# A change to a kernel

A Trainium2 kernel in raw Bass. Each change is traced through the code before it is run; then its result is given, and at the end why.

## The inputs

From the reference program:

~~~python
kernel_name = 'mk_macaron_d1_jaxref_r4_4f53df'
_drawn_inputs = setup_inputs
def setup_inputs(seed: int=0):
    np.random.seed(seed)
    _w = jnp.asarray
    def _L0_attn_setup():
        import jax, jax.numpy as jnp
        import numpy as np
        B, S, D, H, R = (8, 256, 256, 8, 32)
        DH = D // H
        def _lowrank(xh, U, V, b):
            t = jnp.einsum('bshd,hrd->bshr', xh, V)
            return jnp.einsum('bshr,hdr->bshd', t, U) + b
        key = jax.random.key(seed)
        ks = jax.random.split(key, 10)
        p = lambda k, shape: jax.random.normal(k, shape, dtype=jnp.float32) * 0.02
        return {'x': jax.random.normal(ks[0], (B, S, D), dtype=jnp.float32), 'Uq': p(ks[1], (H, DH, R)), 'Vq': p(ks[2], (H, R, DH)), 'bq': p(ks[3], (H, DH)), 'Uk': p(ks[4], (H, DH, R)), 'Vk': p(ks[5], (H, R, DH)), 'bk': p(ks[6], (H, DH)), 'Uv': p(ks[7], (H, DH, R)), 'Vv': p(ks[8], (H, R, DH)), 'bv': p(ks[9], (H, DH))}
    _L0_attn_in = _L0_attn_setup()
    def _L0_ffn_setup():
        import math
        import jax, jax.numpy as jnp
        import numpy as np
        B, T, D = (4, 1024, 256)
        H = 16
        HD = D // H
        CAP = int(1024 * 0.125)
        DFF = int(D * 4 * 2 / 3)
        EPS = 1e-06
        def rmsnorm(x, g):
            return x * jax.lax.rsqrt(jnp.mean(x * x, axis=-1, keepdims=True) + EPS) * g
        key = jax.random.key(seed)
        ks = jax.random.split(key, 9)
        s = lambda k, shape: jax.random.normal(k, shape, jnp.float32) * 0.02
        return {'x': jax.random.normal(ks[0], (B, T, D), jnp.float32), 'w_router': s(ks[1], (D,)), 'W_qkv': s(ks[2], (3 * D, D)), 'W_out': s(ks[3], (D, D)), 'g1': jnp.ones((D,), jnp.float32), 'g2': jnp.ones((D,), jnp.float32), 'W1': s(ks[4], (DFF, D)), 'W2': s(ks[5], (DFF, D)), 'W3': s(ks[6], (D, DFF))}
    _L0_ffn_in = _L0_ffn_setup()
    _d = {'L0_attn_x': _L0_attn_in['x'], 'L0_attn_Uq': _L0_attn_in['Uq'], 'L0_attn_Vq': _L0_attn_in['Vq'], 'L0_attn_bq': _L0_attn_in['bq'], 'L0_attn_Uk': _L0_attn_in['Uk'], 'L0_attn_Vk': _L0_attn_in['Vk'], 'L0_attn_bk': _L0_attn_in['bk'], 'L0_attn_Uv': _L0_attn_in['Uv'], 'L0_attn_Vv': _L0_attn_in['Vv'], 'L0_attn_bv': _L0_attn_in['bv'], 'L0_ffn_w_router': _L0_ffn_in['w_router'], 'L0_ffn_W_qkv': _L0_ffn_in['W_qkv'], 'L0_ffn_W_out': _L0_ffn_in['W_out'], 'L0_ffn_g1': _L0_ffn_in['g1'], 'L0_ffn_g2': _L0_ffn_in['g2'], 'L0_ffn_W1': _L0_ffn_in['W1'], 'L0_ffn_W2': _L0_ffn_in['W2'], 'L0_ffn_W3': _L0_ffn_in['W3']}
    _x0 = _d['L0_attn_x']
    _d['L0_attn_x'] = jax.random.normal(jax.random.fold_in(jax.random.key(seed), 1), (8, 2048, 256), dtype=_x0.dtype)
    del _x0
    return _d
def setup_inputs(seed=0):
    import zlib
    import numpy as np
    out = dict(_drawn_inputs(seed))
    spreads = {'L0_ffn_g1': (1.0, 0.6), 'L0_ffn_g2': (1.0, 0.6)}
    factors = {'L0_attn_Uq': 8.0,
     'L0_attn_Vq': 8.0,
     'L0_attn_bq': 8.0,
     'L0_attn_Uk': 8.0,
     'L0_attn_Vk': 8.0,
     'L0_attn_Uv': 8.0,
     'L0_attn_Vv': 8.0,
     'L0_attn_bv': 4.111,
     'L0_ffn_w_router': 8.0,
     'L0_ffn_W_qkv': 8.0,
     'L0_ffn_W_out': 8.0,
     'L0_ffn_W1': 8.0,
     'L0_ffn_W2': 8.0,
     'L0_ffn_W3': 8.0}
    for name, (base, spread) in spreads.items():
        noise = np.random.default_rng([zlib.crc32(name.encode()), seed]).standard_normal(out[name].shape)
        drawn = base * np.exp(spread * noise) if base else spread * noise
        out[name] = jnp.asarray(drawn.astype(out[name].dtype))
    for name, factor in factors.items():
        out[name] = (out[name] * factor).astype(out[name].dtype)
    return out
~~~

## The kernel

This version passes the check below. Parts that the changes do not touch are left out, as marked.

~~~python
from contextlib import ExitStack, contextmanager
import concourse.bass as bass
from concourse import mybir
P = 128
F32 = mybir.dt.float32
F32R = mybir.dt.float32r
U32 = mybir.dt.uint32
I32 = mybir.dt.int32
ALU = mybir.AluOpType
ACT = mybir.ActivationFunctionType
AX = mybir.AxisListType
B, S, D = 8, 2048, 256
T = S // P
H, DH = 8, 32
HG = P // DH
NG = H // HG
# ... lines 17 to 38 left out
def score_pass(nc, tag, x, add, w_router, y, scores):
# ... lines 40 to 45 left out
    with ExitStack() as ctx:
        used = ctx.enter_context(cleared_semaphores(nc))
        def sb(name, shape, dt=F32):
            return ctx.enter_context(nc.sbuf_tensor(f"{tag}_{name}", shape, dt))
# ... lines 50 to 159 left out
        def _(act):
# ... lines 161 to 176 left out
            act.dma_start(scores, sT[:]).then_inc(s_out, 16)
# ... lines 178 to 185 left out
def pick_tokens(nc, tag, scores, picked):
# ... lines 187 to 189 left out
    with ExitStack() as ctx:
        used = ctx.enter_context(cleared_semaphores(nc))
        def sb(name, shape, dt=F32):
            return ctx.enter_context(nc.sbuf_tensor(f"{tag}_{name}", shape, dt))
# ... lines 194 to 212 left out
        before = sb("before", [P, 2, Q])
# ... lines 214 to 234 left out
        def _(sp):
            sp.dma_start(sc[:], scores.rearrange("(q t) p -> q (t p)", q=Q)).then_inc(loaded, 16)
# ... lines 237 to 313 left out
def routed_ffn(nc, tag, x, add, picked, w_qkvT, w_outT, g1, g2, w1T, w2T, w3T, y):
# ... lines 315 to 317 left out
    NC = D // P
# ... lines 319 to 321 left out
    with ExitStack() as ctx:
        used = ctx.enter_context(cleared_semaphores(nc))
        def sb(name, shape, dt=F32):
            return ctx.enter_context(nc.sbuf_tensor(f"{tag}_{name}", shape, dt))
# ... lines 326 to 390 left out
        exp_done = sem("exp_done")
# ... lines 392 to 482 left out
        def _(dve):
# ... lines 484 to 522 left out
            for i in range(ROUNDS):
# ... lines 524 to 542 left out
                def normalize(s):
                    dve.wait_ge(exp_done, at(s))
# ... lines 545 to 600 left out
        def _(act):
# ... lines 602 to 616 left out
            for i in range(ROUNDS):
# ... lines 618 to 631 left out
                for s in range(NB):
# ... lines 633 to 636 left out
                    last.then_inc(exp_done, 1)
                for s in range(NB):
                    for half in range(2):
                        act.wait_ge(probs_turned, (i * NB + s) * 2 + half + 1)
                        if s >= 2 and half == 0:
                            act.wait_ge(pv_done, at(s - 2))
                        nc.scalar.copy(attT[:, s % 2, half * GH:(half + 1) * GH].rearrange("p (b h) t -> p b (h t)", b=2),
# ... lines 644 to 677 left out
        def _(pe):
            pe.wait_ge(weights_in, WEIGHTS)
            pe.wait_ge(consts, 6)
            for i in range(ROUNDS):
# ... lines 682 to 718 left out
                for s in range(NB):
                    pe.wait_ge(dve_probs_done, at(s))
                    pe.wait_ge(pool_probs_done, at(s))
                    for half in range(2):
                        if s > 0 or half > 0:
                            pe.wait_ge(probsT_copied, (i * NB + s) * 2 + half)
                        for j in range(GH):
                            last = nc.tensor.transpose(ps[:, BANK_PT + j // 4, (j % 4) * P:(j % 4 + 1) * P],
                                                       att[:, s, half * GH + j, :], ident[:])
                        last.then_inc(probs_turned, 1)
                    for half in range(2):
                        pe.wait_ge(probsT_copied, (i * NB + s) * 2 + half + 1)
                        if s >= 2 and half == 0:
                            pe.wait_ge(oT_done, at(s - 2))
                        for j in (0, 2, 4, 6, 1, 3, 5, 7):
                            h = half * GH + j
                            pair = j // 2
                            base = (half * 2 + j % 2) * P
                            ch = half * P + pair * 2 * FD
# ... lines 738 to 784 left out
def project(nc, tag, x, lowrank, biases, v_bias, qk, v_dram):
    with ExitStack() as ctx:
        used = ctx.enter_context(cleared_semaphores(nc))
        def sb(name, shape, dt=F32):
            return ctx.enter_context(nc.sbuf_tensor(f"{tag}_{name}", shape, dt))
# ... lines 790 to 795 left out
        facV = sb("facV", [P, 3, NG, P])
        facU = sb("facU", [P, 3, NG, P])
        w = sb("w", [P, 3, NG, P])
        bias = sb("bias", [P, 2, NG])
# ... lines 800 to 805 left out
        xT = sb("xT", [P, 2, NG, TQ * P])
        hi = sb("hi", [P, 2, 2 * NG, TQ * P], F32R)
        lo = sb("lo", [P, 2, 2 * NG, TQ * P], F32R)
        v = sb("v", [P, 2, TQ, D])
        pT = ctx.enter_context(nc.psum_tensor(f"{tag}_pT", [P, NG, 512], F32))
        pqk = ctx.enter_context(nc.psum_tensor(f"{tag}_pqk", [P, 2 * NG, 512], F32))
        pv = ctx.enter_context(nc.psum_tensor(f"{tag}_pv", [P, 2, 512], F32))
# ... lines 813 to 844 left out
        def _(sp):
            sp.wait_ge(zeroed, 2)
            for n, (u, vt) in enumerate(lowrank):
                for h in range(H):
                    r = (h % HG) * DH
                    sp.dma_start(facV[r:r + DH, n, h // HG, r:r + DH], vt[h]).then_inc(factors_in, 16)
                    sp.dma_start(facU[r:r + DH, n, h // HG, r:r + DH], u[h]).then_inc(factors_in, 16)
# ... lines 852 to 881 left out
        def _(dve):
# ... lines 883 to 886 left out
            nc.vector.tensor_copy(w[:, 2].rearrange("p g c -> p (g c)"), pT[:, 1, 0:NG * P]).then_inc(w_copied, 1)
# ... lines 888 to 918 left out
            def pair(i, last_pair=False):
                for k in range(2):
                    b = i * 2 + k
                    for n in range(NQ):
# ... lines 923 to 930 left out
                        for m in range(2 * NG):
                            dve.wait_ge(hi_done, at * 4 + m + 1)
                            nc.vector.scalar_tensor_tensor(
                                lo[:, n % 2, m], pqk[:, m, :], bias[:, m // NG, m % NG:m % NG + 1],
                                hi[:, n % 2, m].bitcast(F32), ALU.add, ALU.subtract).then_inc(lo_done, 1)
                        dve.wait_ge(v_done, at + 1)
                        for m in range(2):
                            nc.vector.tensor_tensor(v[:, n % 2, 2 * m:2 * m + 2, :],
                                                    pv[:, m, :].rearrange("p (t d) -> p t d", t=2),
# ... lines 940 to 948 left out
            with dve.Fori(0, B // 2 - 1) as i:
                pair(i)
            pair(B // 2 - 1, last_pair=True)
        @block.scalar
        def _(act):
            act.wait_ge(factors_in, FACTORS)
            def roots(b, k):
                act.wait_ge(var_ready, b + 1)
                nc.scalar.activation(sm[:, k, 4, :], sm[:, k, 3, :], ACT.Sqrt).then_inc(std_ready, 1)
            def normal(b, k, n):
                if n == 0:
                    act.wait_ge(affine_ready, b + 1)
                for t in range(n * TQ, (n + 1) * TQ):
                    nc.scalar.activation(xb[:, k, t, :], xb[:, k, t, :], ACT.Identity,
                                         scale=sm[:, k, 6, t:t + 1], bias=sm[:, k, 7, t:t + 1]).then_inc(xh_done, 1)
            roots(0, 0)
            normal(0, 0, 0)
            def pair(i, last_pair=False):
                for k in range(2):
                    b = i * 2 + k
                    for n in range(NQ):
                        at = b * NQ + n
                        act.wait_ge(turned, at + 1)
                        for g in range(NG):
                            nc.scalar.copy(xT[:, n % 2, g, :], pT[:, g, :]).then_inc(xT_copied, 1)
                        if n + 1 < NQ:
                            normal(b, k, n + 1)
                        elif k == 0 or not last_pair:
                            normal(b + 1, 1 - k, 0)
                        act.wait_ge(hi_out[n % 2], b * 32 + (n // 2) * 16)
                        for m in range(2 * NG):
                            act.wait_ge(qk_done, at * 4 + m + 1)
                            nc.scalar.activation(hi[:, n % 2, m], pqk[:, m, :], ACT.Identity,
                                                 bias=bias[:, m // NG, m % NG:m % NG + 1]).then_inc(hi_done, 1)
                        if n == 2 and (k == 0 or not last_pair):
                            roots(b + 1, 1 - k)
            with act.Fori(0, B // 2 - 1) as i:
                pair(i)
            pair(B // 2 - 1, last_pair=True)
        @block.tensor
        def _(pe):
            pe.wait_ge(consts, 2)
            pe.wait_ge(factors_in, FACTORS)
            for n in range(3):
                for g in range(NG):
                    at = (n * NG + g) * P
                    last = nc.tensor.matmul(pT[:, at // 512, at % 512:at % 512 + P], facV[:, n, g, :],
                                            facU[:, n, g, :], start=True, stop=True)
            last.then_inc(w_done, 1)
            pe.wait_ge(w_copied, 2)
            def turn(b, k, n):
                for t in range(TQ):
                    if t == 0 or n == 0:
                        pe.wait_ge(xh_done, b * T + n * TQ + TQ)
                    for g in range(NG):
                        last = nc.tensor.transpose(pT[:, g, t * P:(t + 1) * P],
                                                   xb[:, k, n * TQ + t, g * P:(g + 1) * P], ident[:])
                last.then_inc(turned, 1)
            turn(0, 0, 0)
            def pair(i, last_pair=False):
                for k in range(2):
                    b = i * 2 + k
                    for n in range(NQ):
                        at = b * NQ + n
                        pe.wait_ge(xT_copied, at * NG + NG)
                        for m in range(2 * NG):
                            pe.wait_ge(lo_done, (at - 1) * 4 + m + 1) if n > 0 else pe.wait_ge(lo_done, at * 4)
                            nc.tensor.matmul(pqk[:, m, :], w[:, m // NG, m % NG, :], xT[:, n % 2, m % NG, :],
                                             start=True, stop=True).then_inc(qk_done, 1)
                        if n + 1 < NQ:
                            turn(b, k, n + 1)
                        elif k == 0 or not last_pair:
                            turn(b + 1, 1 - k, 0)
                        pe.wait_ge(v_copied, at * 2)
                        for t in range(TQ):
                            for g in range(NG):
                                last = nc.tensor.matmul(pv[:, t // 2, (t % 2) * D + g * P:(t % 2) * D + (g + 1) * P],
                                                        xT[:, n % 2, g, t * P:(t + 1) * P], w[:, 2, g, :],
                                                        start=True, stop=True)
                        last.then_inc(v_done, 1)
# ... lines 1029 to 1041 stand in the diff
    NC = S // P
    QT = UQ // P
    TILES = NC * HG
    PAIRS = TILES // 2
    BU = NG * NU
    STACK = 3 * DH
    RING = 8
    NQB = 4
    PER_CYC = TILES // NCYC
    SCALE = float(DH) ** -0.5
    pool_chunks = [c for c in range(NC) if c not in RAW_CHUNKS]
    ADDS = len(pool_chunks) - 1
    def adds_through(c):
        return max(pool_chunks.index(c), 1)
    with ExitStack() as ctx:
        used = ctx.enter_context(cleared_semaphores(nc))
        def sb(name, shape, dt=F32):
            return ctx.enter_context(nc.sbuf_tensor(f"{tag}_{name}", shape, dt))
        def psum(name, shape):
            return ctx.enter_context(nc.psum_tensor(f"{tag}_{name}", shape, F32))
        def sem(name):
            handle = nc.alloc_semaphore(f"{tag}_{name}")
            used.append(handle)
            return handle
        qs = sb("qs", [STACK + 1, NQB, HG, UQ], F32R)
        ks = sb("ks", [STACK + 1, NG, HG, S], F32R)
        v = sb("v", [P, NG, NC, P])
        probs = sb("probs", [P, RING, HG, UQ])
        pool_sum = sb("pool_sum", [P, 2, HG, UQ])
        part_max = sb("part_max", [P, HG * QT, 2])
        neg_max = sb("neg_max", [P, HG * QT])
        max_row = sb("max_row", [HG * QT, P], F32R)
        ones = sb("ones", [P, P])
        ident = sb("ident", [P, P])
        oT = sb("oT", [P, UQ])
        zT = sb("zT", [P, UQ])
        rz = sb("rz", [P, QT, HG])
        o = sb("o", [P, 2, QT, HG, DH])
        ps_max = psum("ps_max", [P, 2, 2, 512])
        ps_s = psum("ps_s", [P, 2, UQ])
        ps_acc = psum("ps_acc", [P, UQ])
        ps_misc = psum("ps_misc", [P, 512])
        consts = sem("consts")
        ones_row = sem("ones_row")
        q_in = [sem(f"q_in{n}") for n in range(NQB)]
        k_in = [sem(f"k_in{n}") for n in range(NG)]
        v_in = [sem(f"v_in{n}") for n in range(NG)]
        load_turn = sem("load_turn")
        max_scores = sem("max_scores")
        part_max_done = sem("part_max_done")
        neg_max_done = sem("neg_max_done")
        max_turned = sem("max_turned")
        max_row_done = sem("max_row_done")
        max_in = sem("max_in")
        scores = sem("scores")
        exp_done = sem("exp_done")
        pv_done = sem("pv_done")
        pool_added = sem("pool_added")
        z_done = sem("z_done")
        oT_done = sem("oT_done")
        zT_done = sem("zT_done")
        z_turned = sem("z_turned")
        rz_done = sem("rz_done")
        o_turned = sem("o_turned")
        o_done = sem("o_done")
        o_out = [sem(f"o_out{n}") for n in range(2)]
        block = ctx.enter_context(nc.Block())
        @block.sync
        def _(sp):
            def load_q(b, un):
                g, u, k = un // NU, un % NU, un % NQB
                src = qk[bass.ds(b, 1)].rearrange("a part g (h d) s -> part g d (a h) s", h=HG)
                cols = slice(u * UQ, (u + 1) * UQ)
                for r, part in enumerate((0, 1, 0)):
                    sp.dma_start(qs[r * DH:(r + 1) * DH, k].bitcast(F32), src[part, g, :, :, cols]
                                 ).then_inc(q_in[k], 16)
            def load_kv(b, g):
                src = qk[bass.ds(b, 1)].rearrange("a part g (h d) s -> part g d (a h) s", h=HG)
                for r, part in enumerate((0, 0, 1)):
                    sp.dma_start(ks[r * DH:(r + 1) * DH, g].bitcast(F32), src[part, NG + g]).then_inc(k_in[g], 16)
                sp.dma_start(v[:, g], v_dram[bass.ds(b * S, S), g * P:(g + 1) * P]
                             .rearrange("(c p) d -> p c d", p=P)).then_inc(v_in[g], 16)
            def row_of_max(unit, un):
                sp.wait_ge(max_row_done, unit + 1)
                sp.dma_start(qs[STACK:STACK + 1, un % NQB].bitcast(F32).rearrange("a h (t q) -> a (h t) q", q=P),
                             max_row[:].bitcast(F32)).then_inc(max_in, 16)
            def store(unit, b, un):
                g, u = un // NU, un % NU
# ... lines 1130 to 1138 left out
            row_of_max(0, 0)
            def batch(b, first_batch=False, last=False):
                for un in range(BU):
                    unit = b * BU + un
                    if un + 3 < BU or not last:
                        sp.wait_ge(scores, unit * TILES)
                        sp.sem_inc(load_turn, 1)
                        load_q(b + (un + 3) // BU, (un + 3) % BU)
# ... lines 1147 to 1150 left out
                    if un == NU and not last:
# ... lines 1152 to 1156 left out
                    elif not first_batch:
                        store(unit - 1, b - 1, BU - 1)
                    if un + 1 < BU or not last:
                        row_of_max(unit + 1, un + 1)
                if last:
                    store(b * BU + BU - 1, b, BU - 1)
# ... lines 1163 to 1166 left out
            for k in range(2):
                sp.wait_ge(o_out[k], B * BU // 2 * 16)
        @block.gpsimd
        def _(pool):
# ... lines 1171 to 1175 left out
            for g in range(NG):
                nc.gpsimd.memset(ks[STACK:STACK + 1, g].bitcast(F32), 1.0).then_inc(ones_row, 1)
                pool.wait_ge(ones_row, g + 1)
            def batch(b, first_batch=False):
                for un in range(BU):
                    unit = b * BU + un
                    acc = pool_sum[:, un % 2]
                    for n in range(ADDS):
                        c = pool_chunks[n + 1]
                        pool.wait_ge(exp_done, unit * TILES + c * HG + HG)
# ... lines 1186 to 1197 left out
        def _(dve):
            def part_max_of(unit, m, first_unit=False):
                if m == 0 and not first_unit:
                    dve.wait_ge(neg_max_done, unit)
                dve.wait_ge(max_scores, unit * PAIRS + m + 1)
                nc.vector.reduce_max(part_max[:, m // 2, m % 2:m % 2 + 1], ps_max[:, m % 2], AX.XY
                                     ).then_inc(part_max_done, 1)
                if m == PAIRS - 1:
                    dve.wait_ge(part_max_done, unit * PAIRS + PAIRS)
                    if not first_unit:
                        dve.wait_ge(max_turned, unit)
                    nc.vector.tensor_reduce(neg_max[:], part_max[:], AX.X, ALU.max, negate=True
                                            ).then_inc(neg_max_done, 1)
            for m in range(PAIRS):
                part_max_of(0, m, first_unit=True)
            for m in range(MAX_LEAD):
                part_max_of(1, m)
            def batch(b, first_batch=False, last=False):
                for un in range(BU):
                    unit = b * BU + un
                    carry = un > 0 or not first_batch
                    def invert(prev):
                        dve.wait_ge(z_turned, prev + 1)
                        dve.wait_ge(o_done, prev)
                        nc.vector.reciprocal(rz[:], ps_misc[:].rearrange("p (t h d) -> p t h d", t=QT, h=HG)[:, :, :, 0]
                                             ).then_inc(rz_done, 1)
                    def normalize(prev, un_close):
                        k = (un_close - 1) % BU
                        dve.wait_ge(rz_done, prev + 1)
                        dve.wait_ge(o_turned, prev + 1)
                        if un_close > 2 or not first_batch:
                            dve.wait_ge(o_out[k % 2], (b * (BU // 2) + (un_close - 1) // 2) * 16)
                        nc.vector.tensor_tensor(
                            o[:, k % 2], ps_misc[:].rearrange("p (t h d) -> p t h d", t=QT, h=HG),
                            rz[:].unsqueeze(3).to_broadcast([P, QT, HG, DH]), ALU.mult).then_inc(o_done, 1)
                    for m in range(PAIRS):
                        ahead = un + 1 + (m + MAX_LEAD) // PAIRS
                        if ahead < BU or not last:
                            part_max_of(unit + ahead - un, (m + MAX_LEAD) % PAIRS)
                        if carry and m == TURN_Z_IN * PAIRS // NCYC + 1:
                            invert(unit - 1)
                        if carry and m == TURN_O_IN * PAIRS // NCYC + 1:
                            normalize(unit - 1, un)
                if last:
                    invert(b * BU + BU - 1)
                    normalize(b * BU + BU - 1, BU)
            batch(0, first_batch=True)
            with dve.Fori(1, B - 1) as b:
                batch(b)
            batch(B - 1, last=True)
        @block.scalar
        def _(act):
            def row_of_max(unit, bank, first_unit=False):
                act.wait_ge(max_turned, unit + 1)
                if not first_unit:
                    act.wait_ge(max_in, unit * 16)
                nc.scalar.copy(max_row[:], ps_s[0:HG * QT, bank, 0:P]).then_inc(max_row_done, 1)
            row_of_max(0, 1, first_unit=True)
            def batch(b, first_batch=False, last=False):
                for un in range(BU):
                    unit = b * BU + un
                    carry = un > 0 or not first_batch
                    def free(c):
                        act.wait_ge(pv_done, unit * NC + c - RING + 1)
                        before = 1 if c < RING else 0
                        k = (c - RING) % NC
                        if k in pool_chunks:
                            act.wait_ge(pool_added, (unit - before) * ADDS + adds_through(k))
                    def copy_acc(n):
                        act.wait_ge(pv_done, n * NC)
                        if un > 1 or not first_batch:
                            act.wait_ge(o_turned, n - 1)
                        nc.scalar.copy(oT[:], ps_acc[:]).then_inc(oT_done, 1)
                    def copy_z(n):
                        act.wait_ge(z_done, n)
                        if un > 1 or not first_batch:
                            act.wait_ge(z_turned, n - 1)
                        nc.scalar.copy(zT[:], ps_misc[:]).then_inc(zT_done, 1)
                    for j in range(TILES):
                        c, h = divmod(j, HG)
                        if h == 0 and (carry or c >= RING):
                            free(c)
                        act.wait_ge(scores, unit * TILES + j + 1)
                        nc.scalar.activation(probs[:, c % RING, h], ps_s[:, j % 2], ACT.Exp, scale=SCALE
                                             ).then_inc(exp_done, 1)
                        if carry and j == PER_CYC - 1:
# ... lines 1284 to 1291 stand in the diff
            batch(0, first_batch=True)
            with act.Fori(1, B - 1) as b:
                batch(b)
            batch(B - 1, last=True)
        @block.tensor
        def _(pe):
            def score_for_max(unit, un, m, half, first_unit=False):
                ht, c = m // 2, m % 2 * 2 + half
                h, t = ht // QT, ht % QT
                if half == 0 and (m >= 2 or not first_unit):
                    pe.wait_ge(part_max_done, unit * PAIRS + m - 1)
                last = nc.tensor.matmul(ps_max[:, m % 2, half], qs[0:STACK, un % NQB, h, t * P:(t + 1) * P],
                                        ks[0:STACK, un % BU // NU, h, c * 512:(c + 1) * 512], start=True, stop=True)
                if half == 1:
                    last.then_inc(max_scores, 1)
            def turn_max(unit, bank):
                pe.wait_ge(neg_max_done, unit + 1)
                nc.tensor.transpose(ps_s[0:HG * QT, bank, 0:P], neg_max[:], ident[:]).then_inc(max_turned, 1)
            pe.wait_ge(consts, 2)
            pe.wait_ge(q_in[0], 48)
            pe.wait_ge(k_in[0], 48)
            for m in range(PAIRS):
                for half in range(2):
                    score_for_max(0, 0, m, half, first_unit=True)
            pe.wait_ge(q_in[1], 48)
            turn_max(0, 1)
            for m in range(MAX_LEAD):
                for half in range(2):
                    score_for_max(1, 1, m, half)
            pe.wait_ge(ones_row, NG)
            def batch(b, first_batch=False, last=False):
                for un in range(BU):
                    unit = b * BU + un
# ... lines 1325 to 1331 stand in the diff
                            last = nc.tensor.matmul(ps_acc[h * DH:(h + 1) * DH, :],
                                                    v[:, k // NU, c, h * DH:(h + 1) * DH], probs[:, c % RING, h],
                                                    start=(c == 0), stop=(c == NC - 1))
                        if c in RAW_CHUNKS:
                            if c == RAW_CHUNKS[0] and carry:
                                pe.wait_ge(o_done, n)
                            for h in range(HG):
                                last = nc.tensor.matmul(ps_misc[h * DH:(h + 1) * DH, :], ones[:, 0:DH],
                                                        probs[:, c % RING, h], start=(c == RAW_CHUNKS[0]), stop=False)
                        last.then_inc(pv_done, 1)
                    def close_z(n, k):
                        pe.wait_ge(pool_added, n * ADDS + ADDS)
                        for h in range(HG):
                            last = nc.tensor.matmul(ps_misc[h * DH:(h + 1) * DH, :], ones[:, 0:DH],
                                                    pool_sum[:, k % 2, h], start=False, stop=True)
                        last.then_inc(z_done, 1)
                    def turn_z(n):
                        pe.wait_ge(zT_done, n)
                        for t in range(QT):
                            last = nc.tensor.transpose(ps_misc[:, t * P:(t + 1) * P], zT[:, t * P:(t + 1) * P], ident[:])
                        last.then_inc(z_turned, 1)
                    def turn_o(n):
                        pe.wait_ge(rz_done, n)
                        pe.wait_ge(oT_done, n)
# ... lines 1356 to 1404 stand in the diff
                    turn_o(b * BU + BU)
            batch(0, first_batch=True)
            with pe.Fori(1, B - 1) as b:
                batch(b)
            batch(B - 1, last=True)
def macaron_block(nc, x, qU, qVt, qb, kU, kVt, kb, vU, vVt, vb, w_router, w_qkvT, w_outT, g1, g2, w1T, w2T, w3T,
                  out):
    after_ffn = nc.dram_tensor("after_ffn", [B * S, D], F32).ap()
    attention = nc.dram_tensor("attention", [B * S, D], F32).ap()
    scores = nc.dram_tensor("router_scores", [P, P], F32).ap()
    qk = nc.dram_tensor("qk_parts", [B, 2, 2 * NG, P, S], F32).ap()
    v_dram = nc.dram_tensor("v_tokens", [B * S, D], F32).ap()
    ffn_weights = (w_qkvT, w_outT, g1, g2, w1T, w2T, w3T)
    with nc.sbuf_tensor("picked", [P, B], U32) as picked:
        score_pass(nc, "s1", x, None, w_router, after_ffn, scores)
        pick_tokens(nc, "t1", scores, picked[:])
        routed_ffn(nc, "f1", x, None, picked[:], *ffn_weights, after_ffn)
        project(nc, "pr", after_ffn, [(qU, qVt), (kU, kVt), (vU, vVt)], [qb, kb], vb, qk, v_dram)
        attend(nc, "at", qk, v_dram, attention)
        score_pass(nc, "s2", after_ffn, attention, w_router, out, scores)
        pick_tokens(nc, "t2", scores, picked[:])
        routed_ffn(nc, "f2", after_ffn, attention, picked[:], *ffn_weights, out)
def kernel(L0_attn_x, L0_attn_Uq, L0_attn_Vq, L0_attn_bq, L0_attn_Uk, L0_attn_Vk, L0_attn_bk, L0_attn_Uv, L0_attn_Vv,
           L0_attn_bv, L0_ffn_w_router, L0_ffn_W_qkv, L0_ffn_W_out, L0_ffn_g1, L0_ffn_g2, L0_ffn_W1, L0_ffn_W2,
           L0_ffn_W3):
    import numpy as np
    import concourse.bacc as bacc
    from concourse.bass_utils import run_bass_kernel_spmd
    def columns(a):
        return np.ascontiguousarray(np.asarray(a).reshape(-1, P).T)
    def turned(a):
        return np.ascontiguousarray(np.swapaxes(np.asarray(a), -1, -2))
    arrays = {
        "x": np.ascontiguousarray(np.asarray(L0_attn_x).reshape(B * S, D)),
        "qU": turned(L0_attn_Uq), "qV": np.ascontiguousarray(L0_attn_Vq), "qb": columns(L0_attn_bq),
        "kU": turned(L0_attn_Uk), "kV": np.ascontiguousarray(L0_attn_Vk), "kb": columns(L0_attn_bk),
        "vU": turned(L0_attn_Uv), "vV": np.ascontiguousarray(L0_attn_Vv),
        "vb": np.ascontiguousarray(np.asarray(L0_attn_bv).reshape(D)),
        "w_router": np.ascontiguousarray(L0_ffn_w_router),
        "w_qkvT": turned(L0_ffn_W_qkv), "w_outT": turned(L0_ffn_W_out),
        "g1": columns(L0_ffn_g1), "g2": columns(L0_ffn_g2),
        "w1T": turned(L0_ffn_W1), "w2T": turned(L0_ffn_W2), "w3T": turned(L0_ffn_W3),
    }
    nc = bacc.Bacc("TRN2", target_bir_lowering=False, num_devices=1)
    args = [nc.dram_tensor(f"in_{n}", a.shape, mybir.dt.from_np(a.dtype), kind="ExternalInput").ap()
            for n, a in arrays.items()]
    out = nc.dram_tensor("out", [B * S, D], F32, kind="ExternalOutput").ap()
    macaron_block(nc, *args, out)
    result = run_bass_kernel_spmd(nc, [{f"in_{n}": a for n, a in arrays.items()}], core_ids=[0])
    return result.results[0]["out"].reshape(B, S, D)
~~~

## The check

Each version is built for the chip and then run in the instruction-level simulator with its race detector on. The run must end, and the outputs must be finite and agree with the reference within bounds. A version can fail by a data race, a semaphore race, a deadlock, NaN or inf, wrong values, a read of memory that it has not written, or a refusal by the build. The simulator fills memory that was never written with NaN and refuses most reads of bytes that still belong to an earlier tile.

## Change 1, to the kernel above

~~~diff
--- before.py
+++ after.py
@@ -1029,13 +1029,13 @@
             with pe.Fori(0, B // 2 - 1) as i:
                 pair(i)
             pair(B // 2 - 1, last_pair=True)
-NCYC = 8
+NCYC = 16
 MAX_LEAD = 8
 RAW_CHUNKS = (7, 9, 11, 13, 15)
-CLOSE_Z_IN = 1
-TURN_Z_IN = 3
-TURN_O_IN = 4
-TURN_MAX_AFTER = 6
+CLOSE_Z_IN = 3
+TURN_Z_IN = 6
+TURN_O_IN = 8
+TURN_MAX_IN = 13
 def attend(nc, tag, qk, v_dram, out):
     UQ = 512
     NU = S // UQ
@@ -1284,8 +1284,8 @@
                             copy_acc(unit)
                         if carry and j == (CLOSE_Z_IN + 1) * PER_CYC - 1:
                             copy_z(unit)
-                        if j == (TURN_MAX_AFTER + 1) * PER_CYC - 1 and (un + 1 < BU or not last):
-                            row_of_max(unit + 1, j % 2)
+                        if j == TURN_MAX_IN * PER_CYC and (un + 1 < BU or not last):
+                            row_of_max(unit + 1, 1)
                 if last:
                     copy_acc(b * BU + BU)
                     copy_z(b * BU + BU)
@@ -1325,7 +1325,6 @@
                     carry = un > 0 or not first_batch
                     g, u = un // NU, un % NU
                     def pv(n, k, c):
-                        pe.wait_ge(exp_done, n * TILES + c * HG + HG)
                         if c == 0 and carry:
                             pe.wait_ge(oT_done, n)
                         for h in range(HG):
@@ -1356,49 +1355,56 @@
                         for t in range(QT):
                             last = nc.tensor.transpose(ps_misc[:, t * P:(t + 1) * P], oT[:, t * P:(t + 1) * P], ident[:])
                         last.then_inc(o_turned, 1)
+                    def score(j):
+                        c, h = divmod(j, HG)
+                        nc.tensor.matmul(ps_s[:, j % 2], ks[:, g, h, c * P:(c + 1) * P], qs[:, un % NQB, h, :],
+                                         start=True, stop=True).then_inc(scores, 1)
+                    def max_pair(m):
+                        ahead = un + 1 + (m + MAX_LEAD) // PAIRS
+                        m = (m + MAX_LEAD) % PAIRS
+                        if ahead >= BU and last:
+                            return
+                        if m == 0:
+                            pe.wait_ge(q_in[ahead % NQB], (b * (BU // NQB) + ahead // NQB + 1) * 48)
+                            if ahead % NU == 0:
+                                pe.wait_ge(k_in[ahead // NU % NG], (b + ahead // BU + 1) * 48)
+                        for half in range(2):
+                            score_for_max(unit + ahead - un, ahead, m, half)
                     if u == 0:
                         pe.wait_ge(v_in[g], b * 16 + 16)
+                    pe.wait_ge(max_in, unit * 16 + 16)
                     for i in range(NCYC):
                         if carry and i == TURN_Z_IN:
                             turn_z(unit)
                         if carry and i == TURN_O_IN:
                             turn_o(unit)
-                        for n in range(PER_CYC):
-                            j = i * PER_CYC + n
-                            c, h = divmod(j, HG)
-                            if j == 0:
-                                pe.wait_ge(max_in, unit * 16 + 16)
-                            if j > 1 or carry:
-                                pe.wait_ge(exp_done, unit * TILES + j - 1)
-                            if j == (TURN_MAX_AFTER + 1) * PER_CYC + 1 and (un + 1 < BU or not last):
-                                pe.wait_ge(max_row_done, unit + 2)
-                            if j == 1 and not carry:
+                        turning = i == TURN_MAX_IN and (un + 1 < BU or not last)
+                        j = i * PER_CYC
+                        if i > 0 or carry:
+                            pe.wait_ge(exp_done, unit * TILES + j)
+                        score(j)
+                        if turning:
+                            turn_max(unit + 1, 1)
+                        else:
+                            if i == 0 and not carry:
                                 pe.wait_ge(max_row_done, 1)
-                            nc.tensor.matmul(ps_s[:, j % 2], ks[:, g, h, c * P:(c + 1) * P], qs[:, un % NQB, h, :],
-                                             start=True, stop=True).then_inc(scores, 1)
-                            m, half = divmod(j, 2)
-                            ahead = un + 1 + (m + MAX_LEAD) // PAIRS
-                            m = (m + MAX_LEAD) % PAIRS
-                            if ahead < BU or not last:
-                                if m == 0 and half == 0:
-                                    pe.wait_ge(q_in[ahead % NQB], (b * (BU // NQB) + ahead // NQB + 1) * 48)
-                                    if ahead % NU == 0:
-                                        pe.wait_ge(k_in[ahead // NU % NG], (b + ahead // BU + 1) * 48)
-                                score_for_max(unit + ahead - un, ahead, m, half)
-                        if i == 0:
-                            if carry:
-                                pv(unit - 1, (un - 1) % BU, NC - 2)
-                                pv(unit - 1, (un - 1) % BU, NC - 1)
-                        else:
-                            pv(unit, un, 2 * i - 2)
-                            pv(unit, un, 2 * i - 1)
+                            score(j + 1)
+                        max_pair(2 * i)
+                        max_pair(2 * i + 1)
+                        if turning:
+                            pe.wait_ge(max_row_done, unit + 2)
+                            score(j + 1)
+                        for n in range(2, PER_CYC):
+                            pe.wait_ge(exp_done, unit * TILES + j + n - 1)
+                            score(j + n)
+                        if i > 0:
+                            pv(unit, un, i - 1)
+                        elif carry:
+                            pv(unit - 1, (un - 1) % BU, NC - 1)
                         if carry and i == CLOSE_Z_IN:
                             close_z(unit - 1, un - 1)
-                        if i == TURN_MAX_AFTER and (un + 1 < BU or not last):
-                            pe.wait_ge(exp_done, unit * TILES + (i + 1) * PER_CYC)
-                            turn_max(unit + 1, 1)
                 if last:
-                    pv(b * BU + BU - 1, BU - 1, NC - 2)
+                    pe.wait_ge(exp_done, (b * BU + BU) * TILES)
                     pv(b * BU + BU - 1, BU - 1, NC - 1)
                     close_z(b * BU + BU - 1, BU - 1)
                     turn_z(b * BU + BU)
~~~

### Trace

1. The hunks in order.
   - Constants: `NCYC` 8→16, so `PER_CYC` = 64/16 = 4. `CLOSE_Z_IN` is 3, `TURN_Z_IN` 6, `TURN_O_IN` 8, and `TURN_MAX_IN` = 13 replaces `TURN_MAX_AFTER`. They place hooks on the scalar, vector and tensor engines.
   - Scalar: `row_of_max` moves to j == 52 and reads `ps_s` bank 1.
   - `pv`: its own `exp_done` wait goes (`probs` ring).
   - Tensor loop: one chunk of four scores per cycle, two `max_pair` calls, the turn inside cycle 13 and one `pv` per cycle. It touches `ps_s`, `ps_max`, `ps_acc`, `ps_misc` and their semaphores.
   - Tail: one `pv`, preceded by an `exp_done` wait.

2. Constants on the vector side. `TURN_Z_IN * PAIRS // NCYC + 1` = 6·32//16+1 = 13, formerly 3·32//8+1 = 13. `TURN_O_IN` gives 8·2+1 = 17, formerly 4·4+1 = 17. The vector stream is therefore unchanged. PSUM use stays at 4+2+1+1 = 8 banks.

3. `ps_s` reuse. Can a score overwrite a tile still being read? At cycle i, j = 4i, `exp_done >= unit*64+j` means exps 0..j-1 are done. `score(j)` (bank 0, last reader exp j-2) and `score(j+1)` (bank 1, last reader exp j-1) are both covered. For n=2 the wait is `j+1`, so exp j has left bank 0. For n=3 it is `j+2`, so exp j+1 has left bank 1. In unit 0, cycle 0, there is no exp wait before `score(0)` and `score(1)`: bank 0 is fresh, and bank 1 held the turned maxima of `turn_max(0, 1)`, guarded by `max_row_done` 1 before `score(1)`. At unit 1, cycle 0, the wait is 64, covering tiles 62 and 63. Last trip i=15: j=60, waits 60, 61, 62. Each bank has its wait.

4. The turn at i=13, j=52. The PE waits 52, issues `score(52)` into bank 0, then `turn_max(unit+1, 1)` into bank 1. Exp 51, the last reader of bank 1, is included in 52. The scalar engine does exp 52, then `row_of_max(unit + 1, 1)`: it waits `max_turned >= unit+2` and `max_in >= (unit+1)*16`. `score(53)` into bank 1 comes after `max_row_done >= unit+2`, and exp 53 follows the copy in scalar order. Does the row arrive at a hook the scalar engine can reach? Exp 52 needs only `scores` 53, already issued. No cycle here. The `last` unit drops the hook on both engines by the same condition, `un + 1 < BU or not last`, and `score(j+1)` is then issued in the else branch.

5. Is `neg_max` ready at i=13? `max_pair(m)` maps m=0..23 to pairs 8..31 of unit+1, and m=24..31 to pairs 0..7 of unit+2. Pair 31 is issued at i=11. The vector engine reduces it at loop m=23 and writes `neg_max` after `max_turned >= unit+1`, which the previous unit's turn gave. For unit 0 the preamble's `turn_max(0, 1)` gave 1. `turn_max(unit+1)` waits `neg_max_done >= unit+2`. It closes. A later rewrite of `neg_max` waits `max_turned >= unit+2`.

6. `ps_max`. Within `score_for_max`, half 0 waits `part_max_done >= unit*32+m-1`, so pair m-2 has been reduced. The halves are now adjacent, with half 1 second and still incrementing `max_scores`. For m=24 the wait is (unit+2)·32-1: pair 30 of unit+1, the earlier user of bank pair 0, is done. The q and k waits move into `max_pair` under `m == 0` with the same expressions. At un=7, ahead=9 gives (2b+3)·48 on `q_in[1]`, as before. In the last batch, ahead >= 8 returns, matching the vector condition.

7. `pv` without its wait. Does the PE know chunk i-1 is written? That needs `exp_done >= unit*64+4i`, and the wait before `score(j)` is exactly this number; n=3 adds 4i+2. At i=0 with carry, chunk 15 of unit-1 needs unit·64, again the wait before `score(0)`. Tail: chunk 15 needs 64·64, and `(b * BU + BU) * TILES` = 4096. Count: c=0..14 in the unit's cycles 1..15 and c=15 in the next cycle 0, 16 increments per unit as `free` assumes.

8. Ring. For chunk c, `free` waits `pv_done >= unit*16+c-7`. For c=7 that is unit·16, given at cycle 0 of this unit. For c=8 it is `pv(…,0)`, at cycle 1. For c=15 it is `pv(…,7)`, at cycle 8. All precede on the PE the scores that ACT needs next, so no loop forms. `pool_added` for k=14 (c=6) is (unit-1)·10+10 with 11 pool chunks, and its producing exps are a unit old.

9. `ps_acc`. `copy_acc(unit)` now sits after exp j=3, waiting `pv_done >= unit*16`. The PE issues `pv(unit-1,15)` at the end of cycle 0, needing only `exp_done` unit·64+2. Then `score(4)` needs exp 3, before the copy, and `score(6)` needs exp 4, after it; the copy needs nothing later from the PE. `pv(unit,0)` with start=True comes at i=1 after `oT_done >= unit`. `oT` reuse waits `o_turned >= n-1`, given at cycle 8 of the prior unit.

10. `ps_misc`. The raw chunks 7, 9, 11, 13, 15 run at i=8, 10, 12, 14 and the next cycle 0; `close_z` ends cycle 3. Nothing else writes the bank between: `turn_z` and `turn_o` of the same unit come at or before the start of cycle 8. The Trainium skill's PSUM page says a first matmul clears the written bits of the bank in its quadrants. Each head occupies its own quadrant, so the four starts at c=7 leave each other alone and the group survives to `close_z`.
    - `copy_z` is after exp j=15. `score(15)` is already issued, `close_z` follows it, and its wait n·10+10 concerns the old unit. `turn_z` at i=6 waits `zT_done >= unit`.
    - Invert at DVE m=13 needs `z_turned`, given before pairs 12 and 13. PE pairs 14 and 15 need reductions 12 and 13, both before invert. `turn_o` at i=8 needs `rz_done`, obtainable then.
    - Normalize at m=17 needs pairs 16 and 17, issued in cycle 8 before `pv(…,7)`, whose `o_done >= unit` follows. The bank is not written before it is read out.

11. Synchronization with loads. `load_q` for un+3 overwrites slot (un-1)%4 after `scores >= unit*64`; the old unit's scores, and its max scores a unit earlier, have finished, since the skill's TensorE page says matmuls complete in program order. The max row DMA for unit+1 follows cycle 13, and the PE waits for it before cycle 0 of the next unit. The next `max_in` increment can come only after that wait, through the next turn, so no wait is met by a different increment. The waits guarding `v` in `load_kv` are left out; `pv(unit-1,15)` still falls in cycle 0 and `pv_done` counts are the same. The Pool's waits for `pool_sum` are also left out; `z_done` still rises once per unit.

12. Tail. `close_z(63,7)` waits 640, `turn_z(64)` and `turn_o(64)` match `copy_z(64)` and `copy_acc(64)`. No new operand shape or dtype appears; `turn_max` uses the old transpose form, and start/stop flags are unchanged.

13. Forecast. No fault was found. The riskiest new access is `turn_max(unit + 1, 1)` between two scores, closed by `pe.wait_ge(exp_done, unit * TILES + j)` before it and `pe.wait_ge(max_row_done, unit + 2)` after. The removed `pv` wait is covered by that same `exp_done` line. What remains is the left-out SP and Pool lines, so a pass is expected.

Verdict before the run: it passes the check (chance of passing: 92 in 100).

### Result

The version passed the check. It also gave the right result on a Trainium2 chip.

## Why change 1 passed

A near version deadlocked:

~~~text
DeadlockException: Deadlock detected!
simulate(): machine quiescent with 7 timeline(s) still parked — deadlock:
  The program has branches, so an instruction said to be still to come may never run.
  Core 0: PE is stuck at I-22459 (EventSemaphore, just before kernel.py:1303): at_q_in1 (Sem103) is 768 and must be >= 816. Everything found on this core that adds to it has run; SP I-4861 (DMACopy, kernel.py:1116) is the last in program order.
  Core 0: SP is stuck at I-4901 (EventSemaphore, just before kernel.py:1132): at_o_done (Sem127) is 63 and must be >= 64. DVE I-8130 (TensorTensor, kernel.py:1230) would add 1, but comes 3 instructions after I-8125, where DVE is stuck.
[cut]
~~~

From that version to this one:

~~~diff
--- before.py
+++ after.py
@@ -1363,5 +1363,5 @@
                         ahead = un + 1 + (m + MAX_LEAD) // PAIRS
                         m = (m + MAX_LEAD) % PAIRS
-                        if ahead == BU and last:
+                        if ahead >= BU and last:
                             return
                         if m == 0:
~~~

The easiest place to break is the look-ahead in `max_pair`. With `MAX_LEAD = 8` and `PAIRS` = 32, `ahead` is `un + 1` for m = 0 to 23 and `un + 2` for m = 24 to 31. In the last batch, un = 7 therefore yields both 8 and 9. `if ahead >= BU and last: return` drops both, matching the vector engine's `if ahead < BU or not last`.

The near version tested `ahead == BU`. It dropped 8 but let 9 through at cycle 12. With b = 7, the PE then waited on `q_in[1]` for (7·2 + 9//4 + 1)·48 = 17·48 = 816. The message gives 768 = 16·48, and says everything found that adds to the semaphore has run. `load_q` is skipped there by `if un + 3 < BU or not last`. The PE never reached its tail. SP's wait for `o_done` 64 stands at 63; DVE is likely parked in the final `invert(b * BU + BU - 1)`, on `z_turned`, though the message does not name that wait.

The rule comes from the code: a wait may be issued only if its increments are. Elsewhere, `exp_done >= unit * TILES + j` before `score(j)` covers the chunk that `pv(unit, un, i - 1)` reads, and `max_row_done` guards bank 1 after the turn. The version passed in the simulator and, separately, gave the right result on a Trainium2 chip.

The trace in hindsight. Step 6 closed the near version's risk: it computed `ahead=9` and `(2b+3)·48`, which is 816 at b = 7, and noted that "In the last batch, ahead >= 8 returns". Steps 3, 4 and 7 closed the bank reuse, the turn and the removed `pv` wait. One clause of step 4 is too narrow: exp 52 does not need only `scores` 53, because h == 0 at j = 52 and `free(13)` first waits for `pv_done >= unit*16+6` and for `pool_added`. That `pv` was issued in cycle 6, so the step's conclusion that there is no cycle with the PE stands. Step 11 left open the waits guarding `v` in `load_kv` and the Pool's waits for `pool_sum`, because those lines are left out; the simulator's race detector settles them for the simulated run, and the chip result shows the right output there. Step 13 ranked the turn as riskiest, while the near run failed at the look-ahead guard.

To carry over. When a loop that looks ahead is moved into a helper with an early return, compute every look-ahead value of the last trip and check that the guard skips each one whose loads and consumer work are skipped elsewhere.
